# A change to a kernel

A Trainium2 kernel in raw Bass. Each change is traced through the code before it is run; then its result is given, and at the end why.

## The inputs

The reference program's inputs, by name, type and shape:

~~~text
x: float32 [16, 128, 256]
ctx_1024: float32 [16, 128, 256]
g_xattn: float32 [1]
g_ffn: float32 [1]
L0_xattn_ln_g: float32 [256]
L0_xattn_ln_b: float32 [256]
L0_xattn_cln_g: float32 [256]
L0_xattn_cln_b: float32 [256]
L0_xattn_Wq: float32 [256, 1024]
L0_xattn_Wkv: float32 [256, 128]
L0_xattn_Wo: float32 [1024, 256]
L0_xattn_Wff1: float32 [256, 2048]
L0_xattn_Wff2: float32 [1024, 256]
L0_ffn_gate_w: float32 [8, 256]
L0_ffn_up_w: float32 [8, 256, 256]
L0_ffn_up_b: float32 [8, 256]
L0_ffn_down_w: float32 [8, 256, 256]
L0_ffn_down_b: float32 [8, 256]
L0_ffn_sh_up_w: float32 [256, 256]
L0_ffn_sh_up_b: float32 [256]
L0_ffn_sh_down_w: float32 [256, 256]
L0_ffn_sh_down_b: float32 [256]
~~~

## The kernel

This version passes the check below. Parts that the changes do not touch are left out, as marked.

~~~python
from contextlib import ExitStack
import numpy as np
import concourse.bass as bass
from concourse import mybir
F32 = mybir.dt.float32
F32R = mybir.dt.float32r
I32 = mybir.dt.int32
ALU = mybir.AluOpType
ACT = mybir.ActivationFunctionType
AX = mybir.AxisListType
P = 128
NB, D = 16, 256
H, DH = 16, 64
FF = 1024
NE, HID = 8, 256
KT = D // P
NG = NB // 2
GT = 2 * P
NU = 8
# ... lines 20 to 30 left out
MIX_LAST = [n for n in MIX_MID if n not in ["TXc", "TXx"] + NEXT] + ["RK"]
def mix_index(name, g, first, last):
    if g is None:
# ... lines 34 to 40 left out
def mix_bank(name, g, first, last):
    if g is None or first:
        return mix_index(name, g, first, last) % 3
    return (len(MIX_PRO) + len(MIX_FIRST) + (MIX_LAST if last else MIX_MID).index(name)) % 3
CHUNKS_A = ["wkv", "wq0", "wq1", "ff1_0", "ff2_0", "wo_0", "ff1_1", "ff1_2", "ff2_1", "wo_1", "ff1_3"]
# ... lines 46 to 49 left out
NCA = len(CHUNKS_A)
NPOS = NE + 1
STEPS = 4
ST = 4 * P
TPS = ST // P
TILES = 2 * NB + NE - 1
WINDOW = 4
NWIN = (TILES + 1) // WINDOW
SHIFT = 3
assert (TILES - 3) % WINDOW == 0
NTOK = NB * P
REGION = NTOK + P
PAD_ROW = NE * REGION
NPAD = NE - 1
# ... lines 64 to 70 stand in the diff
NUSE = 10
RING = 8
def program(nc, x, ctx_in, g_xattn, g_ffn, ln_g, ln_b, cln_g, cln_b, Wq, Wkv, Wo, Wff1, Wff2,
            gate_w, up_w, up_b, down_w, down_b, sh_up_w, sh_up_b, sh_down_w, sh_down_b, out):
    stack = ExitStack()
    with stack:
        def sb(name, shape, dt=F32):
            return stack.enter_context(nc.sbuf_tensor(name, shape, dt))
        def sem(name):
            return stack.enter_context(nc.semaphore(name))
# ... lines 81 to 92 left out
        ones, before = gate_t[:, 4 * NE:4 * NE + P], gate_t[:, 4 * NE + P:4 * NE + 2 * P]
# ... lines 94 to 97 left out
        NROW = 4 + NE + 1 + NE
# ... lines 99 to 101 left out
        xs = sb("xs", [P, NB, D])
# ... lines 103 to 117 left out
        rows, dbrow = all_rows[0:NROW, :], all_rows[32:32 + NE + 1, :]
# ... lines 119 to 161 left out
        def pairs(rows, k):
            return rows[:, :, D:ROW].rearrange("p t (e k) -> p t e k", k=2)[:, :, :, k:k + 1].rearrange(
                "p t e k -> p t (e k)")
        tokens, tokens_last = [pairs(rows, 0).bitcast(I32) for rows in (xrow, xrow_last)]
# ... lines 166 to 170 left out
        window = consts[0:1, 272:272 + NWIN].bitcast(I32)
        tile_row = consts[0:1, 288:288 + 40].bitcast(I32)
        turn_f = consts[0:1, 336:336 + TILES + 2]
        turn = turn_f.bitcast(I32)
        iota_tile = consts[0:1, 384:384 + NTAB]
        upto = consts[0:1, 428:428 + NE * NE].rearrange("p (e f) -> p e f", e=NE)
        start_at = consts[0:1, 492:492 + NE].bitcast(I32)
# ... lines 178 to 185 stand in the diff
        upto_n = flat_ct[0:1, 0:NE * NE].rearrange("p (e f) -> p e f", e=NE)
# ... lines 187 to 193 stand in the diff
        hf = xn.rearrange("p a n -> p (a n)").rearrange("p (m n) -> p m n", m=KT)
        slot_rows = nc.dram_tensor("slot_rows", (IDLE_ROW + 4 * P, ROW), F32).ap()
# ... lines 196 to 209 left out
        chunk_split_done = [sem(f"chunk_split_done{n}") for n in range(NCA)]
        ring_hi_done = sem("ring_hi_done")
        ring_ready = sem("ring_ready")
# ... lines 213 to 269 left out
        shared_brow_in = sem("shared_brow_in")
        brow_in = sem("brow_in")
        tables_done = sem("tables_done")
# ... lines 273 to 284 left out
        up_filled = sem("up_filled")
        silu_done = sem("silu_done")
# ... lines 287 to 294 stand in the diff
                i = n % NSTAGE
                return (stage[:, i, :] if i < 2 else spare[:, 0:1024] if i == 2 else slow_stage), i
            i = (0, 1, 3, 0, 1, 3, 2, 0, 1)[n - NCA]
            return (stage[:, i, :] if i < 2 else pr.rearrange("p s h n -> p (s h n)") if i == 2
                    else slow_stage), i
        def tile_loop(eng, step):
            for t in range(-2, WINDOW + 2):
                step(t, t % 4, None)
            with eng.Fori(1, (TILES - 3) // WINDOW - 1) as i:
                for j in range(WINDOW):
                    step(i * WINDOW + (2 + j), (2 + j) % 4, (i, j))
            for t in range(TILES - 1 - WINDOW, TILES + 2):
                step(t, t % 4, None)
        def runs(t):
            return not isinstance(t, int) or 0 <= t < TILES
# ... lines 310 to 319 left out
        def expert_split(c):
            dst = shared if c == 0 else experts[:, (c - 1) * 2048:c * 2048].rearrange("p (m k n) -> p m k n", m=4, k=KT)
            return buffer(NCA + c)[0].rearrange("p (m k n) -> p m k n", m=2, k=KT), dst
        def chunk_loads(n):
            s, _ = buffer(n)
            if n >= NCA:
                c = n - NCA
# ... lines 327 to 344 left out
            eng.wait_ge(stage_full[buffer(n)[1]], stage_value(n))
        def split(eng, n):
# ... lines 347 to 352 stand in the diff
        def _(sp):
            def load_x(g):
                sp.dma_start(xs[:, 2 * g:2 * g + 2, :], x[2 * g:2 * g + 2].rearrange("b p d -> p b d")
                             ).then_inc(x_in[g], 16)
            def load_ctx(g):
                if g > 0:
                    sp.wait_ge(cnorm_done, g)
                sp.dma_start(ct[:, :, :], ctx_in[2 * g:2 * g + 2].rearrange("b p d -> p b d")
                             ).then_inc(ctx_loaded, 16)
            def load_chunk(n):
                buf = buffer(n)[1]
                before = [m for m in range(n) if buffer(m)[1] == buf]
                if before:
                    split(sp, before[-1])
                for dst, src in chunk_loads(n):
                    sp.dma_start(dst, src).then_inc(stage_full[buf], 16)
            load_ctx(0)
            load_x(0)
            for n in range(NCA):
# ... lines 372 to 377 left out
            sp.wait_ge(bias_split, 2)
            for a in range(2):
                for at, r in ((0, slice(5, 5 + NE)), (NE, slice(33, 33 + NE)), (2 * NE, slice(32, 33))):
                    sp.dma_start(bias_rows[a, at:at + r.stop - r.start],
                                 xmT[a][r, 0, (NB - 2) * P:NB * P].bitcast(F32)).then_inc(bias_stored, 16)
            load_ctx(2)
            for c in range(3):
                load_chunk(NCA + c)
            for g in range(3, NG):
                load_ctx(g)
            sp.wait_ge(bias_stored, 16 * 6)
            sp.wait_ge(mix_filled, mix_index("V", NG - 2, False, False) + 1)
            for a in range(2):
                sp.dma_start(shared_brow[a:a + 1, :].bitcast(F32), bias_rows[a, 2 * NE:2 * NE + 1]
                             ).then_inc(shared_brow_in, 16)
            sp.wait_ge(pad_done, 3)
            sp.wait_ge(starts_done, 1)
            for e in range(NE):
                first = sp.value_load(start_at[0:1, e:e + 1], min_val=0, max_val=PAD_ROW - AHEAD)
                sp.dma_start(slot_rows[bass.ds(first, AHEAD)].rearrange("(a p) n -> p a n", p=P),
                             pad_row.unsqueeze(1).broadcast_to((P, AHEAD // P, ROW))).then_inc(pads_stored, 16)
            pads = slot_rows[PAD_ROW:IDLE_ROW].rearrange("(a p) n -> p a n", p=P)
            sp.dma_start(pads[:, :, 0:D], pad_row[:, 0:D].unsqueeze(1).broadcast_to((P, NPAD, D))).then_inc(pads_stored, 16)
            for k in range(NPAD):
                sp.dma_start(pads[:, k, D:ROW], pad_pairs[k % 3].rearrange("p e k -> p (e k)")).then_inc(pads_stored, 16)
            for c in range(3, 6):
                load_chunk(NCA + c)
            sp.wait_ge(pT_filled, NG * NU)
            load_chunk(NCA + 6)
            load_chunk(NCA + 7)
            sp.wait_ge(wo_done, NG * NU)
            for a in range(2):
# ... lines 410 to 419 stand in the diff
                sp.dma_start(rows_g[:, slot_of, :], by_tile[bass.ds(unit, 1), :, 0:D].rearrange("a p n -> p (a n)")
                             ).then_inc(gathered[slot_of], 16)
                sp.dma_start(meta[:, bass.ds(t, 1), :].rearrange("p a n -> p (a n)"),
                             pairs_by_tile[bass.ds(unit, 1), :, bass.ds(packed & (NE - 1), 1), :].rearrange("a p e k -> p (a e k)")
# ... lines 424 to 436 stand in the diff
            with sp.Fori(1, (TILES - 3) // WINDOW) as i:
# ... lines 438 to 444 stand in the diff
            pool.wait_ge(ident_done, 1)
# ... lines 446 to 452 left out
            pool.iota(taken, [[REGION, NE]], base=0, channel_multiplier=0, allow_small_or_imprecise_dtypes=True)
# ... lines 454 to 461 left out
            def split_lo(n):
                src, hi, lo = chunk_split(n)
                pool.wait_ge(chunk_hi_done, n)
                pool.tensor_tensor(lo, src, hi.bitcast(F32), ALU.subtract).then_inc(chunk_split_done[n], 1)
            def transposed_lo(dst, count, ready):
                pool.wait_ge(tfh_done, count)
                pool.tensor_tensor(dst[1][:, :, :], tf[:, :, :], dst[0][:, :, :].bitcast(F32), ALU.subtract
                                   ).then_inc(ready, 1)
            def expert_lo(c):
                src, dst = expert_split(c)
                pool.wait_ge(ring_hi_done, c + 1)
                for m in range(2):
                    done = pool.tensor_tensor(dst[:, 2 * m + 1], src[:, m], dst[:, 2 * m].bitcast(F32), ALU.subtract)
                done.then_inc(ring_ready, 1)
            def send(rows, k):
                pool.indirect_dma_start(slot_rows[:, :], bass.IndirectOffsetOnAxis(ap=slot[:, k:k + 1], axis=0),
                                        rows[:, k // 2, :], None).then_inc(routed, 16)
            def iteration(g, first=False, last=False):
                for s in range(NU):
                    u = g * NU + s
                    pool.wait_ge(rden_done, u + 1)
                    pool.tensor_tensor(pr[:, s % 2], pr[:, s % 2],
                                       rden[:, s % 2, :].unsqueeze(2).broadcast_to((P, 4, P)),
                                       ALU.mult).then_inc(probs_ready, 1)
                    pool.wait_ge(uh_done, u + 1)
                    pool.tensor_tensor(uT[1][:, s % 2, :], uf[:, :], uT[0][:, s % 2, :].bitcast(F32),
                                       ALU.subtract).then_inc(u_ready, 1)
# ... lines 489 to 495 left out
                    if s == 5 and not first:
                        pool.wait_ge(routed, g * 64)
                        pool.tensor_tensor(tokens, tokens, token_step.unsqueeze(2).broadcast_to((P, 2, NE)), ALU.add
# ... lines 499 to 501 left out
                    if s == 2 and last:
# ... lines 503 to 513 left out
                        pool.iota(iota_tile, [[1, NTAB]], base=0, channel_multiplier=0, allow_small_or_imprecise_dtypes=True)
                        pool.iota(tokens_last, [[P, 2], [0, NE]], base=NTOK, channel_multiplier=1).then_inc(pad_done, 1)
# ... lines 516 to 525 stand in the diff
                if not last:
# ... lines 527 to 535 left out
            with pool.Fori(1, NG - 1) as g:
# ... lines 537 to 543 stand in the diff
            pool.wait_ge(token_done, NG + 1)
# ... lines 545 to 548 left out
                pool.dma_start(out[0, r, :], pad_row[r, 0:D]).then_inc(y_added[i], 16)
# ... lines 550 to 556 stand in the diff
                    due = pool.value_load(turn[0:1, t:t + 1], min_val=0, max_val=16)
# ... lines 558 to 568 left out
                pool.indirect_dma_start(out_rows, bass.IndirectOffsetOnAxis(ap=meta[:, t, 0:1].bitcast(I32), axis=0),
                                        ys[:, at:at + D], None, compute_op=ALU.add).then_inc(y_added[t % 4], 16)
# ... lines 571 to 573 left out
        def _(act):
            for i, v in enumerate((ln_g, ln_b, cln_g, cln_b, sh_up_b)):
                act.dma_start(rows[i:i + 1, :], v.rearrange("(a n) -> a n", a=1)).then_inc(rows_in, 16)
            act.dma_start(rows[5:5 + NE, :], up_b).then_inc(rows_in, 16)
            act.dma_start(rows[5 + NE:NROW, :], gate_w).then_inc(rows_in, 16)
            for i, v in enumerate((g_xattn, g_ffn)):
                act.dma_start(gates_in[:, i:i + 1], v.rearrange("(a n) -> a n", a=1).broadcast_to((P, 1))
# ... lines 581 to 584 left out
            def keys_hi(g, first, last):
                b = mix_ps[mix_bank("K", g, first, last)]
                act.wait_ge(mix_filled, mix_index("K", g, first, last) + 1)
                if g is not None:
# ... lines 589 to 614 left out
            def iteration(g, first=False, last=False):
                for s in range(NU + 2):
# ... lines 617 to 635 left out
                    if s == NU and not last:
                        transposed_hi("TXx", g, first, last, xnT[0])
# ... lines 638 to 649 left out
                    if s == 5 and not first:
# ... lines 651 to 658 stand in the diff
                        act.wait_ge(mix_filled, mix_index("X1T", g, first, last) + 1)
# ... lines 660 to 671 left out
            def second_exp(g):
                act.wait_ge(gap_done, g + 1)
                act.activation(second, gap, ACT.Exp).then_inc(gexp_done, 1)
            def expert_hi(c):
                src, dst = expert_split(c)
                landed(act, NCA + c)
                act.activation(dst[:, 0::2], src, ACT.Copy).then_inc(ring_hi_done, 1)
# ... lines 679 to 687 left out
            transposed_hi("TXx", None, False, False, xnT[0])
# ... lines 689 to 700 left out
            def hidden_hi(step):
                for m in range(KT):
                    act.wait_ge(up_filled, step * KT + m + 1)
                    if step > 0:
                        act.wait_ge(h_ready, step * KT + m - KT + 1)
                    act.activation(hf[:, m, :], up_ps[2 * (step % 2) + m][:, :], ACT.Silu, bias=cols[:, m, 4:5]
# ... lines 707 to 728 stand in the diff
            def tile_step(t, c, loop):
                if runs(t):
                    act.wait_ge(tile_up_filled, t + 1)
                    if not (isinstance(t, int) and t < 2):
# ... lines 733 to 737 left out
                if runs(t - 1):
                    act.wait_ge(hT_filled, t)
                    if not (isinstance(t, int) and t < 3):
# ... lines 741 to 745 left out
        def _(dve):
            def norm_step(call, k, lo, hi, g_ctx, g_x, g_x1, after):
# ... lines 748 to 753 left out
                if k < 3:
                    tiles = [None if g_ctx is None else [ct[:, i, :] for i in range(2)],
                             None if g_x is None else x_tiles(g_x), None if g_x1 is None else x_tiles(g_x1)][k]
# ... lines 757 to 821 left out
            def values_lo(g, first, last, gn):
                b = mix_ps[mix_bank("V", g, first, last)]
                dve.wait_ge(vh_done, gn + 1)
                dve.tensor_tensor(vv[1][:, :, DH:2 * DH], turned_values(b), vv[0][:, :, DH:2 * DH].bitcast(F32),
                                  ALU.subtract).then_inc(mix_freed, 1)
            def queries_lo(pair, g, first, last, gn):
                b = mix_ps[mix_bank(f"QP{pair}", g, first, last)]
                dve.wait_ge(qh_done, gn * 4 + (pair + 1))
                dve.tensor_tensor(q[1][:, 2 * pair:2 * pair + 2, :], halves(b, 2),
                                  q[0][:, 2 * pair:2 * pair + 2, :].bitcast(F32), ALU.subtract).then_inc(mix_freed, 1)
            def early_lo(n):
                src, hi, lo = chunk_split(n)
                dve.wait_ge(chunk_hi_done, n)
                dve.tensor_tensor(lo, src, hi.bitcast(F32), ALU.subtract).then_inc(chunk_split_done[n], 1)
# ... lines 836 to 855 left out
            for i, (name, dst, ready) in enumerate((("TXc", cnT, cnT_ready), ("TXx", xnT, xnT_ready))):
                transposed(name, None, False, False, 0)
                dve.wait_ge(tfh_done, i + 1)
                dve.tensor_tensor(dst[1], tf[:, :, :], dst[0].bitcast(F32), ALU.subtract).then_inc(ready, 1)
# ... lines 860 to 868 left out
            dve.tensor_tensor(gw_t[:, 1], gate_cols, gw_t[:, 0].bitcast(F32), ALU.subtract).then_inc(gw_done, 1)
# ... lines 870 to 882 left out
            def x1_lo(g, b):
                at = bass.ds(g * GT, GT)
                dve.wait_ge(xmh_done, g + 1)
                return dve.tensor_tensor(xmT[1][:, :, at], halves(b, KT), xmT[0][:, :, at].bitcast(F32), ALU.subtract)
            def iteration(g, first=False, last=False):
# ... lines 888 to 890 left out
                def small_steps(count):
                    nonlocal at_step
                    for at_step in range(at_step, at_step + count):
                        norm_step(call, at_step, lo, hi, None if last else g + 1, None if last else g + 1,
                                  None if first else g - 1, (xnorm_done, g + 1))
                    at_step += 1
                for s in range(NU + 2):
                    u = g * NU + s
                    if s < NU:
# ... lines 900 to 902 left out
                        dve.tensor_reduce(nmax[:, s % 2, :], halves(sc_ps[s % 2], 4), AX.X, ALU.max, negate=True
                                          ).then_inc(nmax_done, 1)
                    if s == 0 and not first:
# ... lines 906 to 909 left out
                        small_steps(2)
# ... lines 911 to 913 left out
                        norm_apply(call, x_tiles(g + 1), xn[:, 0:2, :], 2, xnorm_done)
# ... lines 915 to 930 stand in the diff
                        take_logits(g - 1, mix_ps[mix_bank("GL", g, first, last)]).then_inc(mix_freed, 1)
# ... lines 932 to 946 left out
                    if 1 <= s <= NU:
                        dve.wait_ge(pTh_done, u)
                        dve.tensor_tensor(pT[1][:, :], t_ps[:, :], pT[0][:, :].bitcast(F32), ALU.subtract
# ... lines 950 to 955 left out
                    if s < NU:
                        b = mix_ps[mix_bank(f"FF{s}", g, first, last)]
                        dve.wait_ge(tanh_done, u + 1)
                        dve.scalar_tensor_tensor(u1[:, :], th[:, :], 1.0, b[:, GT:2 * GT], ALU.add, ALU.mult
                                                 ).then_inc(u1_done, 1)
                        if s in (1, 2, 3):
                            small_steps(1)
# ... lines 963 to 967 left out
                        dve.scalar_tensor_tensor(uf[:, :], b[:, 0:GT], 0.5, u1[:, :], ALU.mult, ALU.mult
# ... lines 969 to 973 left out
                        choice_total(g - 1)
# ... lines 975 to 990 stand in the diff
                        transposed("TXx", g, first, last, g + 1)
# ... lines 992 to 1006 left out
                queries_lo(0, g, first, last, g + 1)
                if not first:
                    slot_sums(g - 1)
                queries_lo(1, g, first, last, g + 1)
# ... lines 1011 to 1019 left out
            def best_experts(n):
                dve.wait_ge(route_step, n * ROUTE_STEPS + 1)
                dve.tensor_tensor(gap, top[:, :, 1], top[:, :, 0], ALU.subtract).then_inc(gap_done, 1)
# ... lines 1023 to 1033 left out
            def choose(n):
                dve.wait_ge(route_step, n * ROUTE_STEPS + 4)
                dve.tensor_tensor(chosen[:, 0:2 * NE].rearrange("p (t e) -> p t e", t=2), hot[:, :, 0, :], hot[:, :, 1, :],
                                  ALU.add).then_inc(chosen_done, 1)
            def choice_total(n):
                dve.wait_ge(gexp_done, n + 1)
                dve.tensor_scalar(total, second, 1.0, 1e-20, ALU.add, ALU.add).then_inc(route_step, 1)
# ... lines 1041 to 1048 left out
            def weight_parts(n):
                dve.wait_ge(route_step, n * ROUTE_STEPS + 7)
                dve.tensor_tensor(weight8, weight.unsqueeze(3).broadcast_to((P, 2, 2, NE)), hot, ALU.mult
                                  ).then_inc(route_step, 1)
            def weight_sums(n, rows):
                dve.wait_ge(route_step, n * ROUTE_STEPS + 8)
                dve.tensor_tensor(pairs(rows, 1), weight8[:, :, 0, :], weight8[:, :, 1, :], ALU.add)
            def token_ranks(b):
                dve.tensor_tensor(rank, b[:, 0:2 * NE].rearrange("p (t e) -> p t e", t=2),
                                  taken.unsqueeze(1).broadcast_to((P, 2, NE)), ALU.add)
                return dve.tensor_copy(added, b[:, 2 * NE:3 * NE])
            def slot_parts(n):
                dve.tensor_tensor(taken, taken, added, ALU.add)
                dve.tensor_tensor(slots8, rank.unsqueeze(2).broadcast_to((P, 2, 2, NE)), hot, ALU.mult
                                  ).then_inc(route_step, 1)
            def slot_sums(n):
                dve.wait_ge(route_step, n * ROUTE_STEPS + 9)
                dve.tensor_reduce(slot_f, slots8, AX.X, ALU.add).then_inc(route_step, 1)
# ... lines 1067 to 1069 left out
            def residual(g):
                dve.wait_ge(wo_done, g * NU + NU)
                at = xs[:, bass.ds(g * 2, 2), :]
                dve.scalar_tensor_tensor(at, halves(out_ps, 2), gates[:, 0:1], at, ALU.mult, ALU.add
# ... lines 1074 to 1077 left out
            for g in range(2, NG):
                dve.wait_ge(x_in[g], 16)
# ... lines 1080 to 1087 stand in the diff
            def add_shared(j):
# ... lines 1089 to 1095 stand in the diff
            links = 0
            def link(ins):
                nonlocal links
                links += 1
                ins.then_inc(table_step, 1)
                dve.wait_ge(table_step, links)
            def tables():
                link(dve.tensor_scalar(count_i.bitcast(I32), taken[0:1, :], P - 1.0, None, ALU.add))
# ... lines 1104 to 1152 stand in the diff
            expert_numbers(g)
            hot_choices(g)
# ... lines 1155 to 1161 left out
            token_ranks(gl[:, GT + 2 * NE:]).then_inc(dn_freed, 1)
            dve.wait_ge(dn_freed, USE_GL + 1)
            slot_parts(g)
            slot_sums(g)
# ... lines 1166 to 1189 stand in the diff
                                      hsT[0][(c + 1) % 2][:, :, :].bitcast(F32), ALU.subtract).then_inc(hT_ready, 1)
                if runs(t - 2):
                    dve.wait_ge(tile_down_filled, t - 1)
                    b = (c + 2) % 4
                    if isinstance(t, int):
# ... lines 1195 to 1198 left out
                        elif n == RING // 2 - 1:
                            dve.wait_ge(ring_ready, NPOS)
                    else:
                        i, j = loop
                        weight = meta[:, bass.ds(i * WINDOW + j, 1), 1:2].rearrange("p a n -> p (a n)")
                        y_at = bass.ds(dve.snap((i & 1) * (WINDOW * D) + j * D), D)
                        dve.wait_ge(y_added[j], i * 16)
                    dve.tensor_scalar(ys[:, y_at], bank[6 + c % 2][:, 0:D], weight, None, ALU.mult).then_inc(y_copied, 1)
            tile_loop(dve, tile_step)
        @block.tensor
        def _(pe):
# ... lines 1210 to 1213 left out
            def mix(name, g, first, last):
                n = mix_index(name, g, first, last)
                if not (isinstance(n, int) and n < 3):
# ... lines 1217 to 1224 left out
            def norm_T(name, g, first, last, gn):
                b = mix(name, g, first, last)
                isx = name == "TXx"
                pe.wait_ge(xnorm_done if isx else cnorm_done, gn + 1)
                transposes(b, xn[:, 0:2] if isx else xn[:, 2:4]).then_inc(mix_filled, 1)
# ... lines 1230 to 1252 left out
            def logits(b, g):
                for k in range(KT):
                    done = matmul3(b[:, 0:GT], [w[k] for w in gw],
                                   [t[:, k, bass.ds(g * GT, GT)] for t in xmT], k == 0, k == KT - 1)
                return done
# ... lines 1258 to 1292 left out
            def iteration(g, first=False, last=False):
# ... lines 1294 to 1296 left out
                for s in range(NU + 2):
# ... lines 1298 to 1315 left out
                    if s == 6 and not last:
                        norm_T("TXc", g, first, last, g + 1)
# ... lines 1318 to 1334 left out
                    if s == 5 and not first:
                        gl = mix("GL", g, first, last)
                        pe.wait_ge(gw_done, 2)
                        pe.wait_ge(mix_freed, mix_index("X1T", g, first, last) + 1)
                        logits(gl, g - 1).then_inc(mix_filled, 1)
                    if s == 0:
# ... lines 1341 to 1348 stand in the diff
                        count_choices(mix("RK", g, first, last)[:, GT:], g - 1).then_inc(ranks_filled, 1)
                    if s == NU:
# ... lines 1351 to 1372 left out
                        done.then_inc(ff2_done, 1)
# ... lines 1374 to 1379 stand in the diff
                values(g, first, last, g + 1)
                queries(0, g, first, last, g + 1)
# ... lines 1382 to 1385 left out
            for k in range(KT):
                done = pe.transpose(bank[0][:, k * NROW:(k + 1) * NROW], rows[:, k * P:(k + 1) * P],
# ... lines 1388 to 1391 left out
            norm_T("TXc", None, False, False, 0)
            norm_T("TXx", None, False, False, 0)
            split(pe, 0)
            keys(None, False, False, 0)
            values(None, False, False, 0)
            split(pe, 1)
            split(pe, 2)
# ... lines 1399 to 1404 left out
            def down_bank(use):
                if use >= 4:
                    pe.wait_ge(dn_freed, use - 3)
                return dn_ps[use % 4]
            def add_bias(b, row):
                pe.matmul(b, pick, shared_brow if row is None else brow[:, bass.ds(row, D)], start=True, stop=False,
# ... lines 1411 to 1419 left out
            def shared_down(j, halves_of=(0, 1)):
                pe.wait_ge(h_ready, KT * j + KT)
                for pair in halves_of:
                    b = down_bank(USE_DOWN[j] + pair)
                    for i in range(2):
                        t = 2 * pair + i
                        add_bias(b[:, i * D:(i + 1) * D], None)
                        for k in range(KT):
                            done = matmul3(b[:, i * D:(i + 1) * D], [hh[:, j % 2, a, k, t * P:(t + 1) * P] for a in range(2)],
                                           [shared[:, 2 + a, k, 0:D] for a in range(2)], False, k == KT - 1)
                    done.then_inc(dn_filled, 1)
# ... lines 1431 to 1434 left out
            split(pe, NCA)
# ... lines 1436 to 1440 left out
            shared_up(2)
# ... lines 1442 to 1458 stand in the diff
            def tile_step(t, c, loop):
# ... lines 1460 to 1467 stand in the diff
                if loop is None and t == -2:
                    pe.wait_ge(silu_done, KT * (TPS - 1))
                if loop is None and t == 1:
                    pe.wait_ge(dn_freed, NUSE)
                if t == 0 if loop is None and t < WINDOW else k == 0:
                    w = loop[0] if loop else max(t - 2, 0) // WINDOW
                    experts_of = pe.value_load(window[0:1, bass.ds(w, 1)])
# ... lines 1475 to 1480 stand in the diff
                        done = matmul3(b, [x[:, c % 2, kt, :] for x in xg], [expert_w(e)(a, kt, 0, HID) for a in range(2)],
                                       False, kt == KT - 1)
                    done.then_inc(tile_up_filled, 1)
                if runs(t + 2):
                    g = (c + 2) % 4
                    pe.wait_ge(gathered[g], loop[0] * 32 + 64 if loop else 32 * ((t + 2) // 4 + 1))
# ... lines 1487 to 1496 left out
                if runs(t - 2):
                    e = pe.snap((experts_of >> (SHIFT * k)) & (NE - 1))
                    b = bank[6 + c % 2][:, 0:D]
                    pe.wait_ge(hT_ready, t - 1)
                    if not (isinstance(t, int) and t < 4):
# ... lines 1502 to 1525 left out
~~~

## The check

Each version is built for the chip and then run in the instruction-level simulator with its race detector on. The run must end, and the outputs must be finite and agree with the reference within bounds. A version can fail by a data race, a semaphore race, a deadlock, NaN or inf, wrong values, a read of memory that it has not written, or a refusal by the build. The simulator fills memory that was never written with NaN and refuses most reads of bytes that still belong to an earlier tile.

## Change 1, to the kernel above

~~~diff
--- before.py
+++ after.py
@@ -64,7 +64,7 @@
 IDLE_ROW = PAD_ROW + NPAD * P
 ROW = D + 2 * NE
 AHEAD = 2 * GT + P
-NTAB = 44
+NTAB = 40
 ROUTE_STEPS = 10
 USE_X1T, USE_GL = 0, 1
 USE_DOWN = [2, 4, 6, 8]
@@ -178,8 +178,9 @@
         meta = th[:, 0:2 * TILES].rearrange("p (t n) -> p t n", n=2)
         flat_ct = ct.rearrange("p a n -> p (a n)")
         tile_cmp = flat_ct[0:1, 0:NTAB * NE].rearrange("p (t e) -> p t e", e=NE)
-        tile_e, tile_start, tile_unit = [flat_ct[0:1, 352 + NTAB * i:352 + NTAB * (i + 1)] for i in range(3)]
-        tile_new = tile_start
+        tile_e, tile_sum, tile_m = [flat_ct[0:1, 352 + NTAB * i:352 + NTAB * (i + 1)] for i in range(3)]
+        tile_new = tile_sum
+        past = flat_ct[0:1, 472:480]
         ntiles, ends = flat_ct[0:1, 484:492], flat_ct[0:1, 492:500]
         pack = flat_ct[0:1, 500:500 + NWIN]
         count_i, count_t = slots8[0:1, 0, 0, :], slots8[0:1, 0, 1, :]
@@ -187,7 +188,6 @@
         xg = kz
         hs = ct
         hsT = [wkv, odd_h]
-        tile_m = flat_ct[0:1, 0:NTAB]
         pad_pairs = [flat_ct[:, 2 * NE * i:2 * NE * (i + 1)].rearrange("p (e k) -> p e k", k=2) for i in range(3)]
         ys = norm_probs.rearrange("p a n -> p (a n)")
         hh = q_t.rearrange("p a m n -> p (a m n)").rearrange("p (s a m n) -> p s a m n", s=2, a=2, m=KT)
@@ -287,8 +287,10 @@
         hh_done = sem("hh_done")
         h_ready = sem("h_ready")
         dn_filled = sem("dn_filled")
+        gl_filled = sem("gl_filled")
         dn_freed = sem("dn_freed")
         written = sem("written")
+        stored = sem("stored")
         block = stack.enter_context(nc.Block())
         def buffer(n):
             if n < NCA:
@@ -347,6 +349,8 @@
             eng.wait_ge(chunk_split_done[n] if n < NCA else ring_ready, 1 if n < NCA else n - NCA + 1)
         def turned_values(b):
             return b[:, 0:2 * P].rearrange("p (i n) -> p i n", i=2)[:, :, DH:P]
+        def tiles_of(rows, j):
+            return rows[2 + TPS * j:2 + TPS * j + TPS].rearrange("b p d -> p b d")
         def halves(bank_ap, two):
             return bank_ap[:, :].rearrange("p (a n) -> p a n", a=two)
         @block.sync
@@ -410,10 +414,6 @@
                 sp.dma_start(brow[a:a + 1, :].bitcast(F32),
                              bias_rows[a, 0:2 * NE].rearrange("(o r) d -> o (r d)", o=1)).then_inc(brow_in, 16)
             load_chunk(NCA + 8)
-            def store_tiles(j):
-                sp.wait_ge(dn_freed, USE_DOWN[j] + 2)
-                sp.dma_start(out[2 + TPS * j:2 + TPS * j + TPS].rearrange("b p d -> p b d"), xs[:, TPS * j:TPS * j + TPS, :]
-                             ).then_inc(written, 16)
             def load_tile(t, slot_of):
                 packed = sp.value_load(tile_row[0:1, bass.ds(t, 1)], min_val=0, max_val=(IDLE_ROW // P) * 16 - 1)
                 unit = sp.snap(packed >> 4)
@@ -424,13 +424,12 @@
                              ).then_inc(gathered[slot_of], 16)
             by_tile = slot_rows.rearrange("(a p) n -> a p n", p=P)
             pairs_by_tile = by_tile[:, :, D:ROW].rearrange("a p (e k) -> a p e k", k=2)
-            store_tiles(0)
+            sp.wait_ge(dn_freed, USE_DOWN[0] + 2)
+            sp.dma_start(tiles_of(out, 0), xs[:, 0:TPS, :]).then_inc(written, 16)
             sp.wait_ge(tables_done, 1)
             sp.wait_ge(routed, 64 * (NG + 1))
             for t in range(4):
                 load_tile(t, t)
-            for j in range(1, TPS):
-                store_tiles(j)
             for t in range(4, 7):
                 sp.wait_ge(gT_filled, t - 3)
                 load_tile(t, t % 4)
@@ -438,7 +437,7 @@
                 for j in range(WINDOW):
                     sp.wait_ge(gT_filled, i * WINDOW + j)
                     load_tile(i * WINDOW + (3 + j), (3 + j) % 4)
-            sp.wait_ge(written, 16 * TPS)
+            sp.wait_ge(written, 16)
         @block.gpsimd
         def _(pool):
             pool.memset(ident[:, :], 0.0).then_inc(ident_done, 1)
@@ -516,10 +515,8 @@
                         pool.wait_ge(pad_done, 2)
                         pool.affine_select(out=upto, in_=upto, compare_op=ALU.is_ge, fill=0.0,
                                            base=0, pattern=[[1, NE], [-1, NE]], channel_multiplier=0).then_inc(pad_done, 1)
-                    if s == 6 and last:
-                        expert_lo(0)
-                    if s == 7 and last:
-                        expert_lo(1)
+                    if s in (5, 6) and last:
+                        expert_lo(s - 5)
                     if first:
                         for n in CHUNK_SLOT.get(s, []):
                             split_lo(n)
@@ -537,7 +534,6 @@
                 iteration(g)
             iteration(NG - 1, last=True)
             expert_lo(2)
-            expert_lo(3)
             pool.wait_ge(pads_stored, 16 * (NE + 1 + NPAD))
             pool.wait_ge(slots_done, NG)
             pool.wait_ge(row_copied, NG)
@@ -550,7 +546,18 @@
             pool.wait_ge(slots_done, NG + 1)
             for k in range(4):
                 send(xrow_last, k)
-            pool.wait_ge(written, 16 * TPS)
+            def store_tiles(j):
+                pool.wait_ge(dn_freed, USE_DOWN[j] + 2)
+                pool.dma_start(tiles_of(out, j), xs[:, TPS * j:TPS * j + TPS, :]).then_inc(stored, 16)
+            pool.wait_ge(ring_ready, 5)
+            expert_lo(5)
+            store_tiles(1)
+            expert_lo(6)
+            store_tiles(2)
+            expert_lo(7)
+            store_tiles(3)
+            pool.wait_ge(written, 16)
+            pool.wait_ge(stored, 16 * (TPS - 1))
             for t in range(TILES):
                 pool.wait_ge(y_copied, t + 1)
                 if t >= 1:
@@ -651,8 +658,8 @@
                         act.wait_ge(x1norm_done, g)
                         act.wait_ge(routed, g * 64)
                         act.activation(xrow[:, :, 0:D], xn[:, 0:2, :], ACT.Copy).then_inc(row_copied, 1)
-                    if s in (5, 6) and last:
-                        expert_hi(s - 5)
+                    if s in (4, 5) and last:
+                        expert_hi(s - 4)
                     if s == 6 and not first:
                         second_exp(g - 1)
                     if s == 4 and not first:
@@ -707,22 +714,22 @@
                                    ).then_inc(silu_done, 1)
                     act.wait_ge(silu_done, step * KT + m + 1)
                     if m == 0 and step >= 2:
-                        act.wait_ge(dn_filled, USE_DOWN[step - 2] + 2)
+                        act.wait_ge(dn_filled, USE_DOWN[step - 2] + 1)
                     act.activation(hh[:, step % 2, 0, m, :], hf[:, m, :], ACT.Copy).then_inc(hh_done, 1)
             expert_hi(2)
             hidden_hi(0)
+            hidden_hi(1)
             expert_hi(3)
             act.wait_ge(dn_filled, USE_X1T + 1)
             act.wait_ge(bias_stored, 16 * 6)
             x1_hi(NG - 1, dn_ps[USE_X1T % 4])
+            hidden_hi(2)
             expert_hi(4)
-            hidden_hi(1)
+            second_exp(NG - 1)
+            hidden_hi(3)
             expert_hi(5)
-            second_exp(NG - 1)
-            hidden_hi(2)
             act.wait_ge(ff2_done, NG * NU)
             expert_hi(6)
-            hidden_hi(3)
             expert_hi(7)
             act.wait_ge(wo_done, NG * NU)
             expert_hi(8)
@@ -915,16 +922,16 @@
                     if s == 7 and not first:
                         choice_inverse(g - 1)
                     if s == 1:
-                        small_steps(4)
-                    elif s in (2, 3):
-                        small_steps(1)
+                        queries_lo(2, g, first, last, g)
+                    if s in (1, 2, 3):
+                        small_steps((2, 2, 1)[s - 1])
                     if s == 1 and last:
                         dve.wait_ge(xnT_ready, NG)
                         dve.tensor_copy(start_at, taken[0:1, :]).then_inc(starts_done, 1)
                     if s >= 2:
                         attended_lo(u - 2)
                     if s in (2, 3):
-                        small_steps(5 - s)
+                        small_steps(s)
                     if s == 5 and not last:
                         norm_apply(call, [ct[:, i, :] for i in range(2)], xn[:, 2:4, :], 0, cnorm_done)
                     if s == 6 and not first:
@@ -975,16 +982,14 @@
                     if s == 7 and not first:
                         dve.wait_ge(routed, g * 64)
                         weight_sums(g - 1, xrow)
-                    if s == 0:
-                        queries_lo(2, g, first, last, g)
                     if s == 2:
                         queries_lo(3, g, first, last, g)
                     if s == 0 and first:
                         dve.wait_ge(ctx_loaded, 32)
                         dve.wait_ge(x_in[1], 16)
                         small_steps(2)
-                    if s == 0:
-                        small_steps(1)
+                    if s == 3:
+                        small_steps(2)
                     if s == 3 and not first:
                         norm_apply(call, x_tiles(g - 1), xn[:, 0:2, :], 4, x1norm_done)
                     if s == NU - 1 and not last:
@@ -1080,8 +1085,8 @@
             with dve.Fori(1, NG - 1) as g:
                 iteration(g)
             iteration(NG - 1, last=True)
-            def hidden_lo(step):
-                for m in range(KT):
+            def hidden_lo(step, ms=(0, 1)):
+                for m in ms:
                     dve.wait_ge(hh_done, step * KT + m + 1)
                     dve.tensor_tensor(hh[:, step % 2, 1, m, :], hf[:, m, :], hh[:, step % 2, 0, m, :].bitcast(F32),
                                       ALU.subtract).then_inc(h_ready, 1)
@@ -1089,7 +1094,7 @@
                 for pair in range(2):
                     use = USE_DOWN[j] + pair
                     at = xs[:, TPS * j + 2 * pair:TPS * j + 2 * pair + 2, :]
-                    dve.wait_ge(dn_filled, use + 1)
+                    dve.wait_ge(dn_filled, use)
                     dve.wait_ge(dn_freed, use)
                     dve.scalar_tensor_tensor(at, halves(dn_ps[use % 4], 2), gates[:, 1:2], at, ALU.mult, ALU.add
                                              ).then_inc(dn_freed, 1)
@@ -1104,49 +1109,54 @@
                 link(dve.tensor_scalar(count_t.bitcast(I32), count_i.bitcast(I32), 7, None, ALU.logical_shift_right))
                 link(dve.scalar_tensor_tensor(ntiles, iota_e[0:1, :], -float(REGION // P), count_t.bitcast(I32),
                                               ALU.mult, ALU.add))
+                dve.tensor_scalar(past, ntiles, -16.0, 16.0 * (REGION // P) + 1.0, ALU.mult, ALU.add)
                 link(dve.tensor_tensor(upto_n, upto, ntiles.unsqueeze(1).broadcast_to((1, NE, NE)), ALU.mult))
                 link(dve.tensor_reduce(ends, upto_n, AX.X, ALU.add))
-                ends_t = ends.unsqueeze(1).broadcast_to((1, NTAB, NE))
-                link(dve.tensor_tensor(tile_cmp, iota_tile.unsqueeze(2).broadcast_to((1, NTAB, NE)), ends_t, ALU.is_ge))
+                link(dve.tensor_tensor(tile_cmp, iota_tile.unsqueeze(2).broadcast_to((1, NTAB, NE)),
+                                       ends.unsqueeze(1).broadcast_to((1, NTAB, NE)), ALU.is_ge))
                 link(dve.tensor_reduce(tile_e, tile_cmp, AX.X, ALU.add))
-                link(dve.tensor_tensor(tile_cmp, tile_cmp, ends_t, ALU.mult))
-                link(dve.scalar_tensor_tensor(tile_unit, tile_e, float(REGION // P), iota_tile, ALU.mult, ALU.add))
-                link(dve.tensor_reduce(tile_start, tile_cmp, AX.X, ALU.max))
-                dve.tensor_scalar(tile_m, tile_e, NE - 1.0, None, ALU.min)
-                link(dve.tensor_tensor(tile_unit, tile_unit, tile_start, ALU.subtract))
-                dve.scalar_tensor_tensor(tile_row[:, 0:40], tile_unit[:, 0:40], 16.0, tile_m[:, 0:40], ALU.mult, ALU.add
-                                         ).then_inc(tables_done, 1)
+                link(dve.tensor_tensor(tile_cmp, tile_cmp, past.unsqueeze(1).broadcast_to((1, NTAB, NE)), ALU.mult))
+                link(dve.tensor_reduce(tile_sum, tile_cmp, AX.X, ALU.add))
+                dve.scalar_tensor_tensor(tile_row, iota_tile, 16.0, tile_sum, ALU.mult, ALU.add).then_inc(tables_done, 1)
+            def window_table():
+                link(dve.tensor_scalar(tile_m, tile_e, NE - 1.0, None, ALU.min))
+                by_window = tile_m.rearrange("p (w k) -> p w k", k=WINDOW)
+                link(dve.tensor_copy(pack, by_window[:, 0:NWIN, 0]))
+                for k in range(1, WINDOW):
+                    link(dve.scalar_tensor_tensor(pack, by_window[:, 0:NWIN, k], float(1 << (SHIFT * k)), pack,
+                                                  ALU.mult, ALU.add))
+                for k in range(WINDOW, WINDOW + 2):
+                    link(dve.scalar_tensor_tensor(pack[:, 0:NWIN - 1], by_window[:, 1:NWIN, k - WINDOW],
+                                                  float(1 << (SHIFT * k)), pack[:, 0:NWIN - 1], ALU.mult, ALU.add))
+                dve.tensor_copy(window, pack).then_inc(tables_done, 1)
             def turn_table():
                 n = TILES - 1
                 link(dve.tensor_tensor(tile_new[:, 0:n], tile_e[:, 1:TILES], tile_e[:, 0:n], ALU.not_equal))
                 link(dve.scalar_tensor_tensor(tile_new[:, 0:n], tile_e[:, 1:TILES], float(NE), tile_new[:, 0:n],
                                               ALU.is_lt, ALU.mult))
                 dve.tensor_scalar(turn[:, 1:TILES], tile_new[:, 0:n], 16.0, None, ALU.mult)
-                by_window = tile_m.rearrange("p (w k) -> p w k", k=WINDOW)
-                link(dve.tensor_copy(pack, by_window[:, 0:NWIN, 0]))
-                for k in range(1, WINDOW + 2):
-                    link(dve.scalar_tensor_tensor(pack, by_window[:, k // WINDOW:k // WINDOW + NWIN, k % WINDOW],
-                                                  float(1 << (SHIFT * k)), pack, ALU.mult, ALU.add))
-                dve.tensor_copy(window, pack).then_inc(tables_done, 1)
             def expert_lo(c):
                 src, dst = expert_split(c)
                 dve.wait_ge(ring_hi_done, c + 1)
                 dve.wait_ge(ring_ready, c)
                 dve.tensor_tensor(dst[:, 1::2], src, dst[:, 0::2].bitcast(F32), ALU.subtract).then_inc(ring_ready, 1)
             g = NG - 1
+            hidden_lo(0, (0,))
             residual(g)
             dve.wait_ge(x1_done, NG)
             for k in range(LN_STEPS):
+                if k == 3:
+                    hidden_lo(0, (1,))
                 norm_step(NG + 1, k, 4, 6, None, None, g, (x1norm_done, g))
             norm_apply(NG + 1, x_tiles(g), xrow_last[:, :, 0:D], 4, x1norm_done)
-            hidden_lo(0)
+            hidden_lo(1)
             dve.wait_ge(dn_filled, USE_X1T + 1)
             x1_lo(g, dn_ps[USE_X1T % 4]).then_inc(dn_freed, 1)
-            expert_lo(4)
+            expert_lo(3)
             gl = dn_ps[USE_GL % 4]
-            dve.wait_ge(dn_filled, USE_GL + 1)
+            dve.wait_ge(gl_filled, 1)
             dve.tensor_copy(lgT_last, gl[0:NE, 0:GT]).then_inc(lgt_done, 1)
-            hidden_lo(1)
+            hidden_lo(2)
             link(take_logits(g, gl))
             best_logits(g)
             best_experts(g)
@@ -1166,24 +1176,23 @@
             dve.wait_ge(routed, 64 * NG)
             slot_numbers(g)
             add_shared(0)
-            expert_lo(5)
-            hidden_lo(2)
+            hidden_lo(3)
+            expert_lo(4)
+            add_shared(1)
             dve.wait_ge(pad_done, 3)
             dve.wait_ge(pads_stored, 16 * (NE + 1 + NPAD))
             tables()
-            add_shared(1)
+            window_table()
             turn_table()
-            expert_lo(6)
-            hidden_lo(3)
-            expert_lo(7)
-            add_shared(2)
-            expert_lo(8)
-            add_shared(3)
             def tile_step(t, c, loop):
                 if runs(t + 2):
                     dve.wait_ge(xgh_done, t + 3)
                     dve.tensor_tensor(xg[1][:, c % 2], halves(bank[c % 2], 4)[:, 0:2, :], xg[0][:, c % 2].bitcast(F32),
                                       ALU.subtract).then_inc(xg_ready, 1)
+                if isinstance(t, int) and t < 0:
+                    add_shared(t + 4)
+                if isinstance(t, int) and t == -1:
+                    expert_lo(8)
                 if runs(t - 1):
                     dve.wait_ge(hTh_done, t)
                     dve.tensor_tensor(hsT[1][(c + 1) % 2][:, :, :], halves(bank[4 + (c + 1) % 2], 4)[:, 0:2, :],
@@ -1341,8 +1350,6 @@
                         queries(2, g, first, last, g)
                     if s == 2:
                         queries(3, g, first, last, g)
-                    if s == NU - 1 and not last:
-                        norm_T("TXx", g, first, last, g + 1)
                     if s == NU and not last:
                         keys(g, first, last, g + 1)
                     if s == NU and last:
@@ -1374,6 +1381,8 @@
                     if 2 <= s <= NU:
                         chunk([5, 9][(s - 2) // 4])
                         project(u - 2, s - 2, False)
+                    if s == NU - 1 and not last:
+                        norm_T("TXx", g, first, last, g + 1)
                 attend(g * NU + (NU - 1), NU - 1, False)
                 if last:
                     return
@@ -1442,17 +1451,18 @@
             pe.wait_ge(mix_freed, len(MIX_PRO) + len(MIX_FIRST) + (NG - 2) * len(MIX_MID) + len(MIX_LAST))
             pe.wait_ge(x1norm_done, NG)
             transposes(down_bank(USE_X1T), xrow_last).then_inc(dn_filled, 1)
+            pe.wait_ge(shared_brow_in, 32)
+            shared_down(0, (0,))
             gl = down_bank(USE_GL)
             pe.wait_ge(dn_freed, USE_X1T + 1)
-            logits(gl, NG - 1).then_inc(dn_filled, 1)
-            pe.wait_ge(shared_brow_in, 32)
-            shared_down(0, (0,))
+            logits(gl, NG - 1).then_inc(gl_filled, 1)
+            shared_down(0, (1,))
             pe.wait_ge(lgt_done, NG)
             turn_logits(gl, lgT_last)
-            shared_down(0, (1,))
+            shared_down(1, (0,))
             count_choices(gl[:, GT + 2 * NE:], NG - 1).then_inc(ranks_filled, 1)
-            shared_down(1)
             shared_up(3)
+            shared_down(1, (1,))
             shared_down(2)
             shared_down(3)
             experts_of = None
@@ -1460,8 +1470,6 @@
                 nonlocal experts_of
                 k = loop[1] if loop else t - 2 if t < 2 else (t - 2) % WINDOW
                 if loop is None and t == 0:
-                    for n in range(NE):
-                        split(pe, NCA + 1 + n)
                     pe.wait_ge(brow_in, 32)
                     pe.wait_ge(tables_done, 2)
                     pe.wait_ge(silu_done, KT * TPS)
@@ -1475,6 +1483,10 @@
                 if runs(t):
                     e = pe.snap((experts_of >> (SHIFT * (k + 2))) & (NE - 1))
                     b = bank[2 + c % 2][:, 0:HID]
+                    if loop is None and t < 4:
+                        pe.wait_ge(ring_ready, e + 2)
+                    elif loop is None and t == 4:
+                        split(pe, NCA + NE)
                     pe.wait_ge(xg_ready, t + 1)
                     add_bias(b, e * D)
                     for kt in range(KT):
~~~

### Trace

**Step 1. The diff, hunk by hunk.**
- `NTAB` 44 → 40.
- In `flat_ct`, `tile_unit` and `tile_start` give way to `tile_sum`; `tile_m` moves off columns 0:44; `past` is new at 472:480.
- New semaphores `gl_filled` and `stored`; new helper `tiles_of`.
- SP keeps only store 0; stores 1 to 3 move to Pool, counted by `stored`.
- Pool: `expert_lo(0)` and `(1)` one `s` earlier; `expert_lo(3)` dropped; 5, 6, 7 added behind `ring_ready` 5.
- Activation: `expert_hi` 0 and 1 at s = 4, 5; tail reordered; the `dn_filled` wait is one lower.
- Vector iteration: `queries_lo(2)` at s = 1; `small_steps` regrouped.
- Vector tail: split `hidden_lo`, `dn_filled` wait one lower, new tables, `expert_lo` 3, 4, 8, and `add_shared(2)`, `(3)` inside `tile_step`.
- PE: `TXx` later in s = 7; tail reordered; expert waits per tile.

**Step 2. Table layout.** `ct` holds 2·256 = 512 columns. `tile_cmp` is 0:320, `tile_e` 352:392, `tile_sum` 392:432, `tile_m` 432:472, `past` 472:480, `ntiles` 484:492, `ends` 492:500, `pack` 500:510. None overlap. `upto_n` at 0:64 is read under a `link` before `tile_cmp` is written. `past` has no link of its own, but four linked operations lie between it and its reader, so the counts after it cover it.

**Step 3. Does the new formula give the same row?** REGION // P = 2176 / 128 = 17, so `past` = 273 − 16·ntiles. With E experts ended at tile t, `tile_row` = 16t + 273E − 16·start = 16·(17E + t − start) + E. The unit is right. Past the last used tile E = 8, where the old low field held 7: `packed & (NE - 1)` now selects pair column 0. Is that column written? `pads[:, k, D:ROW]` receives all 2·NE columns from `pad_pairs`, so memory is written; the fill of `pad_pairs` is left out. The largest packed value is 16·142 + 8 = 2280, under 143·16 − 1 = 2287. Loads end at t = 8·4 + 3 + 3 = 38, inside 40 entries.

**Step 4. Window packing.** 40 = 10 windows of 4, and NWIN = 10. For k = 4, 5 the code adds `by_window[:, 1:NWIN, k - WINDOW]` to `pack[:, 0:NWIN - 1]`, nine on nine. Window 9 lacks entries 4 and 5. It serves t = 38 to 40: t = 38 uses entry 2 for up and entry 0 for down, t = 39 and 40 use entries 1 and 2 for down. The snap at tile 39 is not run. Values stay under 2^18, exact in fp32.

**Step 5. Does `turn_table`, now after `window_table`, race with `hs = ct`?** Activation's write to `hs` follows `tile_up_filled` 1, and PE waits `pe.wait_ge(xg_ready, t + 1)` first. That increment comes from Vector's `tile_step(-2)`, which follows `turn_table` in its FIFO. Pool reads `turn` after `y_copied`. Ordered.

**Step 6. `dn_filled` counts.** PE now gives X1T 1, use 2 → 2, use 3 → 3, up to use 9 → 9; the logits go to `gl_filled`. `dve.wait_ge(dn_filled, use)` fits each. Activation's `USE_DOWN[step - 2] + 1` is 3 for step 2 and 5 for step 3, both halves of the older step, so `hh` is not overwritten early. `dn_freed` stays X1T 1, GL 2, then 4, 6, 8, 10; reuse waits are 1 for use 4 and 2 for use 5, the right banks.

**Step 7. Use 2 now precedes the wait for `dn_freed` 1; could its bank still be read?** PE has already waited for the full `mix_freed` total and `x1norm_done` NG. The latter is incremented after `residual(g)` in Vector order, and Vector's earlier reads precede it. Nothing printed reads that bank later. The bank aliases are left out.

**Step 8. Tail for a cycle.** `hidden_hi(1)` needs `h_ready` 1 and 2; Vector gives 1 before `residual` and 2 at k = 3. Of the Activation tail, k < 3 needs only `hh_done` 1, for `hidden_lo(0, (0,))` ahead of it; `hidden_hi(0)` gives that before `hidden_hi(1)`. PE use 2 needs `h_ready` 2. `x1_hi` needs `dn_filled` 1, given before. Then `x1_lo`, logits, use 3, `dn_filled` 3, `hidden_hi(2)`, `hidden_lo(2)`. Meanwhile `lgt_done` precedes `hidden_lo(2)`, so `turn_logits` proceeds. `second_exp(NG - 1)` follows `expert_hi(4)`, whose chunk waits only for `ring_ready` 2. `hidden_hi(3)` needs use 5, which needs `dn_freed` 2 from `token_ranks`; that needs `count_choices`, earlier on PE. `hidden_lo(3)` follows `add_shared(0)`, needing only 2 and 3. No cycle.

**Step 9. `ring_ready` across engines.** Pool gives 1, 2, 3; Vector's `expert_lo(3)` waits 3 and gives 4, then 5; Pool waits 5 and gives 6, 7, 8; Vector's `expert_lo(8)` waits 8 and gives 9. One order only. SP's chunk 7 waits 4 and chunk 8 waits 5; both come before the tile loads and depend on nothing after them.

**Step 10. The late adds.** Pool's store 2 needs `dn_freed` 8, given at Vector t = −2, which needs gathered tile 0. SP loads that after `tables_done` 1 and `routed`, both before Pool's blocking point. Pool then does `expert_lo(7)`, and Vector at t = −1 does `add_shared(3)` before waiting for 8. PE's shared downs 2 and 3 need `dn_freed` up to 6, given by `add_shared(1)` before the tables. PE at t = 1 waits `dn_freed` 10, due at Vector t = −1, whose `xgh_done` 2 needs PE only up to t = −1. It closes.

**Step 11. Expert reads.** `pe.wait_ge(ring_ready, e + 2)`: expert e is chunk e + 1, ready at count e + 2. Tiles 0 to 3 each wait; t = 4 waits 9. Downs use experts already waited for. A register expression as a wait value already occurs in `loop[0] * 32 + 64`. `ys` is first written at t = 2, after `expert_lo(8)` on the same queue has waited for all other ring readers.

**Step 12. Output.** Pool waits `written` 16 and `stored` 48, the full sum of three DMAs, before the accumulating DMAs. The Trainium skill's DMA page warns that a partial count on a shared semaphore proves nothing; here only the total is awaited.

**Step 13. Iteration.** Old norm steps: 3 + 5 + 5 + 4 = 17. New: 2 + 3 + 5 + 7 = 17, complete before `norm_apply(..., 4, x1norm_done)` at s = 3. `queries_lo(2)` still frees between FF0 and FF1 on the printed lines. `TXx` on PE moves past printed lines with no `mix` call for s = 7; Vector frees FF7 before it and K follows at s = 8, so the list order holds. Lines 1298 to 1315, 1318 to 1334, 1351 to 1372 and 911 to 913 are left out.

**Step 14. Weighing.** No printed line yields a fault. The riskiest new access is PE's read of expert weights at tiles 0 to 3 while later chunks are still being split; `pe.wait_ge(ring_ready, e + 2)` with the single order of step 9 closes it. Residual doubt lies in the hidden `pad_pairs` fill and the bank aliases. The forecast is a pass.

Verdict before the run: it passes the check (chance of passing: 82 in 100).

### Result

The version passed the check. It also gave the right result on a Trainium2 chip.

## Why change 1 passed

A near version failed with a semaphore race:

~~~text
SemaphoreRace: SP (I-259) waits for semaphore $130 ring_ready >= 5, which can be met by DVE (I-3513) (incremented it to 5) and also by Pool (I-912) (incremented it to 6): on hardware the wait may pass after either.
~~~

From that version to this one:

~~~diff
--- before.py
+++ after.py
@@ -550,4 +550,5 @@
                 pool.wait_ge(dn_freed, USE_DOWN[j] + 2)
                 pool.dma_start(tiles_of(out, j), xs[:, TPS * j:TPS * j + TPS, :]).then_inc(stored, 16)
+            pool.wait_ge(ring_ready, 5)
             expert_lo(5)
             store_tiles(1)
~~~

It holds because every `ring_ready` count from 1 to 9 has one fixed source, though Pool and Vector both increment it. Pool gives 1 to 3. Vector's `dve.wait_ge(ring_ready, c)` takes 3 for `expert_lo(3)`, giving 4, then 5 after `expert_lo(4)`. `pool.wait_ge(ring_ready, 5)` holds Pool back until then; it gives 6, 7, 8, and Vector's `expert_lo(8)` waits for 8.

The near version lacks only that Pool line. Pool's `expert_lo` itself waits just for `ring_hi_done`, 6 for c = 5. Chunk 5 shares buffer 3 with chunk 2, so its load needs `ring_ready` 3 only, and `slots_done`, whose increment is on a left-out line, appears to be raised by `slot_numbers(g)`, before Vector's `add_shared(0)`, `hidden_lo(3)` and `expert_lo(4)`. Nothing orders Pool's increment after Vector's fifth or after SP's wait for 5.

The message says so: SP's wait for 5 can be met by the Vector or the Pool increment. That wait is likely the one for chunk 8, which reuses chunk 4's buffer 1. Met by Pool's, it would let SP overwrite the buffer while `expert_lo(4)` still reads it (not run). The deciding rule, that an increment which a wait does not count must be ordered after that wait or after the increments it counts, fits the message. The changed version itself also gave the right result on a chip.

The trace in hindsight. The forecast was right. Step 9 decided it: it wrote out the `ring_ready` sequence, including "Pool waits 5 and gives 6, 7, 8", which is the very line the near version lacks. Step 14 ranked PE's expert read as the riskiest access, but closed it by that same order. Recounted: 17 norm steps before and after, `dn_filled` 1 to 9, `dn_freed` 10, largest packed value 2280, `stored` 48. Steps 3, 7, 8 and 13 rested partly on left-out lines (the `pad_pairs` fill, bank aliases, helper bodies such as `norm_step` and `shared_up`, the iteration bodies), as did step 11 on what `ys` aliases. The pass and the chip's right result settle those doubts for this version.

To carry over. When a change moves some producers of a counted semaphore to another engine, write down which engine gives each count and, for each wait, what orders every increment it does not count after that wait or after the increments it counts. An engine that waits only for its input data may increment early.
